# A change to a kernel

A Trainium2 kernel in raw Bass. Each change is traced through the code before it is run; then its result is given, and at the end why.

## The reference

~~~python
import numpy as np
import jax
import jax.numpy as jnp
def _softmax(x, axis=-1):
    return jax.nn.softmax(x, axis=axis)
def _gelu(x):
    return jax.nn.gelu(x, approximate=True)
def _silu(x):
    return jax.nn.silu(x)
def _sigmoid(x):
    return jax.nn.sigmoid(x)
def _layernorm(x, axis=-1, eps=1e-05):
    m = jnp.mean(x, axis=axis, keepdims=True)
    v = jnp.var(x, axis=axis, keepdims=True)
    return (x - m) / jnp.sqrt(v + eps)
def _scatter_add(tgt, idx, src, axis=0):
    return tgt.at[idx].add(src)
def _segment_sum(src, seg, n):
    return jax.ops.segment_sum(src, seg, n)
kernel_name = 'mk_gnn_preln_d2_gnn_r32_5c0507'
def setup_inputs(seed: int=0):
    np.random.seed(seed)
    _w = jnp.asarray
    def _rec_inputs():
        import jax
        import jax.numpy as jnp
        _gk = jax.random.key(seed)
        x = -0.000202 + 1 * jax.random.normal(jax.random.fold_in(_gk, 1), (3125, 64), jnp.float32)
        _s = jax.random.randint(jax.random.fold_in(_gk, 2), (50000,), 0, 3125, jnp.int32)
        _d = jax.random.randint(jax.random.fold_in(_gk, 3), (50000,), 0, 3125, jnp.int32)
        _loop = jnp.arange(3125, dtype=jnp.int32)
        src = jnp.concatenate([_s, _d, _loop])
        dst = jnp.concatenate([_d, _s, _loop])
        _o = jnp.argsort(dst, stable=True)
        src = src[_o]
        dst = dst[_o]
        edge_weight1 = -0.000414295 + 0.999828 * jax.random.normal(jax.random.fold_in(_gk, 13), (103125, 1), jnp.float32)
        return (x, src, dst, edge_weight1)
    x, src, dst, edge_weight1 = _rec_inputs()
    def _L0_gnn_setup():
        import jax, jax.numpy as jnp
        import numpy as np
        N_NODES = 3125
        N_EDGES = 50000
        IN_FEAT = 64
        OUT_FEAT = 64
        key = jax.random.key(seed)
        k1, k2, k3, k4, k5 = jax.random.split(key, 5)
        x = jax.random.normal(k1, (N_NODES, IN_FEAT), dtype=jnp.float32)
        row = jax.random.randint(k2, (N_EDGES,), 0, N_NODES, dtype=jnp.int32)
        col = jax.random.randint(k3, (N_EDGES,), 0, N_NODES, dtype=jnp.int32)
        col = jnp.where(col == row, (col + 1) % N_NODES, col)
        edge_index = jnp.stack([row, col], axis=0)
        W = jax.random.normal(k4, (2, IN_FEAT, OUT_FEAT), dtype=jnp.float32) * 0.05
        b = jax.random.normal(k5, (OUT_FEAT,), dtype=jnp.float32) * 0.05
        return {'x': x, 'edge_index': edge_index, 'W': W, 'b': b}
    _L0_gnn_all = _L0_gnn_setup()
    _L0_gnn_in = {k: v for k, v in _L0_gnn_all.items() if k in ('W', 'b')}
    del _L0_gnn_all
    def _L1_gnn_setup():
        import jax, jax.numpy as jnp
        import numpy as np
        N = 3125
        E = 50000
        H = 64
        T = 2
        def gru_cell(x, h, W_ih_t, W_hh_t, b_ih_t, b_hh_t):
            gi = x @ W_ih_t.T + b_ih_t
            gh = h @ W_hh_t.T + b_hh_t
            ir, iz, inn = jnp.split(gi, 3, axis=1)
            hr, hz, hn = jnp.split(gh, 3, axis=1)
            r = jax.nn.sigmoid(ir + hr)
            z = jax.nn.sigmoid(iz + hz)
            n = jnp.tanh(inn + r * hn)
            return (1.0 - z) * n + z * h
        key = jax.random.key(seed)
        ks = jax.random.split(key, 12)
        hv = jax.random.normal(ks[0], (N, H), dtype=jnp.float32)
        he = jax.random.normal(ks[1], (E, 1), dtype=jnp.float32)
        src = jax.random.randint(ks[2], (E,), 0, N, dtype=jnp.int32)
        dst = jax.random.randint(ks[3], (E,), 0, N, dtype=jnp.int32)
        s_msg = 1.0 / np.sqrt(2 * H + 1)
        W_msg = jax.random.uniform(ks[4], (T, 2 * H, 2 * H + 1), jnp.float32, -s_msg, s_msg)
        b_msg = jax.random.uniform(ks[5], (T, 2 * H), jnp.float32, -s_msg, s_msg)
        s_gru = 1.0 / np.sqrt(H)
        W_ih = jax.random.uniform(ks[6], (T, 3 * H, 2 * H), jnp.float32, -s_gru, s_gru)
        W_hh = jax.random.uniform(ks[7], (T, 3 * H, H), jnp.float32, -s_gru, s_gru)
        b_ih = jax.random.uniform(ks[8], (T, 3 * H), jnp.float32, -s_gru, s_gru)
        b_hh = jax.random.uniform(ks[9], (T, 3 * H), jnp.float32, -s_gru, s_gru)
        return {'hv': hv, 'he': he, 'src': src, 'dst': dst, 'W_msg': W_msg, 'b_msg': b_msg, 'W_ih': W_ih, 'W_hh': W_hh, 'b_ih': b_ih, 'b_hh': b_hh}
    _L1_gnn_all = _L1_gnn_setup()
    _L1_gnn_in = {k: v for k, v in _L1_gnn_all.items() if k in ('W_msg', 'b_msg', 'W_ih', 'W_hh', 'b_ih', 'b_hh')}
    del _L1_gnn_all
    return {'x': x, 'src': src, 'dst': dst, 'edge_weight1': edge_weight1, 'L0_gnn_W': _L0_gnn_in['W'], 'L0_gnn_b': _L0_gnn_in['b'], 'L1_gnn_W_msg': _L1_gnn_in['W_msg'], 'L1_gnn_b_msg': _L1_gnn_in['b_msg'], 'L1_gnn_W_ih': _L1_gnn_in['W_ih'], 'L1_gnn_W_hh': _L1_gnn_in['W_hh'], 'L1_gnn_b_ih': _L1_gnn_in['b_ih'], 'L1_gnn_b_hh': _L1_gnn_in['b_hh']}
def reference(x, src, dst, edge_weight1, L0_gnn_W, L0_gnn_b, L1_gnn_W_msg, L1_gnn_b_msg, L1_gnn_W_ih, L1_gnn_W_hh, L1_gnn_b_ih, L1_gnn_b_hh):
    import jax
    import jax.numpy as jnp
    def _L0_gnn_ref(x, edge_index, W, b):
        import jax, jax.numpy as jnp
        import numpy as np
        N_NODES = 3125
        N_EDGES = 50000
        IN_FEAT = 64
        OUT_FEAT = 64
        row, col = (edge_index[0], edge_index[1])
        ones = jnp.ones((edge_index.shape[1],), dtype=x.dtype)
        deg = jax.ops.segment_sum(ones, row, num_segments=N_NODES)
        dis = jnp.where(deg > 0, jax.lax.rsqrt(jnp.maximum(deg, 1.0)), 0.0)
        w = -(dis[row] * dis[col])
        def prop(h):
            return jax.ops.segment_sum(w[:, None] * h[row], col, num_segments=N_NODES)
        tx0 = x
        tx1 = prop(x)
        out = tx0 @ W[0] + tx1 @ W[1] + b
        return jax.nn.relu(out)
    def _L1_gnn_ref(hv, he, src, dst, W_msg, b_msg, W_ih, W_hh, b_ih, b_hh):
        import jax, jax.numpy as jnp
        import numpy as np
        N = 3125
        E = 50000
        H = 64
        T = 2
        def gru_cell(x, h, W_ih_t, W_hh_t, b_ih_t, b_hh_t):
            gi = x @ W_ih_t.T + b_ih_t
            gh = h @ W_hh_t.T + b_hh_t
            ir, iz, inn = jnp.split(gi, 3, axis=1)
            hr, hz, hn = jnp.split(gh, 3, axis=1)
            r = jax.nn.sigmoid(ir + hr)
            z = jax.nn.sigmoid(iz + hz)
            n = jnp.tanh(inn + r * hn)
            return (1.0 - z) * n + z * h
        n_nodes = hv.shape[0]
        n_rounds = W_msg.shape[0]
        for t in range(n_rounds):
            feat = jnp.concatenate([hv[dst], hv[src], he], axis=1)
            act = feat @ W_msg[t].T + b_msg[t]
            a = jax.ops.segment_sum(act, dst, num_segments=n_nodes)
            hv = gru_cell(a, hv, W_ih[t], W_hh[t], b_ih[t], b_hh[t])
        return hv
    edge_index = jnp.stack([src, dst])
    h = jnp.maximum(_layernorm(x, axis=-1), 0.0)
    x = x + _L0_gnn_ref(h, edge_index, L0_gnn_W, L0_gnn_b)
    h = jnp.maximum(_layernorm(x, axis=-1), 0.0)
    x = x + _L1_gnn_ref(h, edge_weight1, src, dst, L1_gnn_W_msg, L1_gnn_b_msg, L1_gnn_W_ih, L1_gnn_W_hh, L1_gnn_b_ih, L1_gnn_b_hh)
    return x
_drawn_inputs = setup_inputs
def setup_inputs(seed=0):
    import zlib
    import numpy as np
    out = dict(_drawn_inputs(seed))
    spreads = {}
    factors = {'L1_gnn_b_hh': 2.81}
    for name, (base, spread) in spreads.items():
        noise = np.random.default_rng([zlib.crc32(name.encode()), seed]).standard_normal(out[name].shape)
        drawn = base * np.exp(spread * noise) if base else spread * noise
        out[name] = jnp.asarray(drawn.astype(out[name].dtype))
    for name, factor in factors.items():
        out[name] = (out[name] * factor).astype(out[name].dtype)
    return out
~~~

## The kernel

This version passes the check below. Parts that the changes do not touch are left out, as marked.

~~~python
import numpy as np
import concourse.bass as bass
import concourse.mybir as mybir
from concourse.alu_op_type import AluOpType as ALU
F32, BF16, FP16, I32 = mybir.dt.float32, mybir.dt.bfloat16, mybir.dt.float16, mybir.dt.int32
U32 = mybir.dt.uint32
ACT = mybir.ActivationFunctionType
AX = mybir.AxisListType
N, F, E = 3125, 64, 103125
P, NB = 125, 25
EROWS, EP = 125, 825
D = 13
SLOTS = 4
WCAP = 128 * SLOTS
KEYS = D * NB
KPAD = KEYS + 1
NPAIR = -(-N // (2 * D))
PAIRS = 4
TURNS = NPAIR // PAIRS
NW = 2 * NPAIR
NDIF = 5
DC = NW * D
NWT = 256
COUNT_MAX = 256
MAGIC = 1.5 * 2 ** 23
EPS = 1e-5
G, NG = 5, 5
PARTS = 3 * F
SLOT = 256
XW = F + 4
GATES = 4 * F
REC = 4
ACC = F + 2
PH_WORDS = 9010
def build_program(nc, x, src, dst, ew, w0, b0, wmsg, bmsg, wih, whh, bih, bhh, out):
    from contextlib import ExitStack
    ctx = ExitStack()
    sb = lambda name, shape, dt: ctx.enter_context(nc.sbuf_tensor(name, shape, dt))
    sem = lambda name: ctx.enter_context(nc.semaphore(name))
    recs = nc.dram_tensor("edge_records", (E * REC,), F32).ap()
    weight_sums = nc.dram_tensor("weight_sums", (3, DC * NB), F32).ap()
    feat_rows = nc.dram_tensor("feature_rows", (N, F), F32).ap()
    with ctx:
        counts = sb("counts", [128, NB, DC], BF16)
        xs = sb("xs", [P, NB, F], F32)
        state = sb("state", [P, NB, XW], F32)
        ident = sb("ident", [128, 128], F32)
        identb = sb("identb", [128, 128], BF16)
        w01 = sb("w01", [128, F], F32)
        bias0 = sb("bias0", [P, F], F32)
        wc1 = sb("wc1", [128, 2, 3 * F], F32)
        wc2 = sb("wc2", [XW, 2, GATES], F32)
        dis = sb("dis", [P, NB], F32)
        ndis = sb("ndis", [P, NB], F32)
# ... lines 55 to 58 left out
        ps = ctx.enter_context(nc.psum_tensor("ps", [128, 8, 512], F32))
# ... lines 60 to 89 left out
        acc = g_(NB * ACC, parts=P).rearrange("p (b f) -> p b f", f=ACC)
# ... lines 91 to 107 left out
        r_ = Carve(phase[:, :], PH_WORDS)
        parts = [r_((NB * (PARTS + 1) + 1) // 2, dt=BF16)[:, 0:NB * (PARTS + 1)].rearrange(
            "p (b f) -> p b f", f=PARTS + 1) for _ in range(2)]
        x1 = r_(G * 2 * F, parts=P).rearrange("p (b f) -> p b f", f=2 * F)
        x2 = r_(G * XW, parts=P).rearrange("p (b f) -> p b f", f=XW)
        wsums = phase[0:P, r_.at:r_.at + 3 * NB * NB].rearrange("p (k b c) -> p k b c", k=3, b=NB)
        assert 3 * NB * NB <= G * 2 * (P + F)
        xT = r_(G * 2 * P).rearrange("p (b c n) -> p b c n", b=G, c=2)
        rz = r_(G * 2 * F, parts=P).rearrange("p (b f) -> p b f", f=2 * F)
        nn = r_(G * 2 * F, parts=P).rearrange("p (b f) -> p b f", f=2 * F)
        ua = r_(G * F, parts=P).rearrange("p (b f) -> p b f", f=F)
        ub = r_(G * F, parts=P).rearrange("p (b f) -> p b f", f=F)
        stat = r_(4 * G, parts=P).rearrange("p (k b) -> p k b", k=4)
# ... lines 121 to 131 left out
        ps_sum = [ps[:, 3 * k:3 * k + 3, :].rearrange("p a (c f) -> p (a c) f", f=SLOT) for k in range(2)]
        ps_T, ps_G = ps[:, 6, :].rearrange("p (s n) -> p s n", s=4), ps[:, 7, 0:GATES]
# ... lines 134 to 154 left out
        counted = sem("counted")
        state_ready = sem("state_ready")
        sums_ready = sem("sums_ready")
        x1_state, x1_ready = sem("x1_state"), sem("x1_ready")
        trans_done = sem("trans_done")
        trans_out = sem("trans_out")
        gates_done = sem("gates_done")
        gates_out = sem("gates_out")
        tanh_in, tanh_out = sem("tanh_in"), sem("tanh_out")
        var_in, std_out = sem("var_in"), sem("std_out")
        result_ready, stored = sem("result_ready"), sem("stored")
# ... lines 166 to 170 left out
            def link(ins, wait=True):
                count[0] += 1
                ins.then_inc(s, 1)
                if wait:
                    eng.wait_ge(s, count[0])
                return count[0]
# ... lines 177 to 181 left out
        out_v = out.rearrange("(b p) f -> p b f", p=P)
        N_WEIGHTS = 2 + 2 * 7
        def out_count(t, k):
            if isinstance(k, int) and k < 0:
                return out_count(t - 1, k + NB)
            return k + 1 if t == 0 else NB + 2 * NB * (t - 1) + 2 * (k + 1)
        at = {}
        block = ctx.enter_context(nc.Block())
        @block.vector
        def _(v):
# ... lines 192 to 261 left out
            def write_parts(to, gb, source, a):
                hi, mid, lo = (parts[to][0:P, gb, k * F:(k + 1) * F] for k in range(3))
                link(nc.vector.tensor_copy(hi, source))
                link(tt(a, source, hi, ALU.subtract))
                link(nc.vector.tensor_copy(mid, a))
                return tt(lo, a, mid, ALU.subtract)
            def scale_by_degree(fast):
# ... lines 269 to 275 left out
                if not fast:
# ... lines 277 to 279 left out
                for g in range(NG):
                    gb = slice(g * G, (g + 1) * G)
                    link(tt(ub, state[:, gb, 0:F], bc(dis[:, gb], G), ALU.mult))
                    link(write_parts(0, gb, ub, ua))
                for k in range(2):
                    link(nc.vector.memset(parts[k][0:P, :, PARTS:], 1.0))
                at["features", fast] = link.count[0]
            def gathered_sums(k, index, width):
                link(nc.vector.memset(acc[:, :, :], 0.0))
                with v.Fori(0, EP) as r:
                    v.wait_ge(g_in, 48 * (k * EP + r + 1))
                    nc.vector.tensor_copy(g_idf, g_idx[:, index:index + 1]).then_inc(g_hot, 1)
                    v.wait_ge(g_hot, 2 * (k * EP + r) + 1)
                    ts(hot_n, iota_n, g_idf, None, ALU.is_equal).then_inc(g_hot, 1)
                    v.wait_ge(g_summed, k * EP + r + 1)
                    for b in range(4):
                        n = min(7, NB - 7 * b)
                        a = acc[:, 7 * b:7 * b + n, 0:width]
                        s = ps[0:P, b, 0:7 * ACC].rearrange("p (s f) -> p s f", f=ACC)[:, 0:n, 0:width]
                        tt(a, a, s, ALU.add).then_inc(g_added, 1)
                    v.wait_ge(g_added, 4 * (k * EP + r + 1))
            def sums_to_x1(t, g, fast):
                gb = slice(g * G, (g + 1) * G)
                v.wait_ge(x1_state, t * NG + g + 1)
                if fast:
                    v.wait_ge(sums_ready, t * NG + g + 1)
                    s = ps_sum[(t * NG + g) % 2]
                    i = red(ua if t == 0 else x1[:, :, F:], s[0:P, 0:G, 0:PARTS].rearrange("p b (k f) -> p b f k", k=3),
                            AX.X, ALU.add)
                    if t > 0:
                        i.then_inc(x1_ready, 1)
                        return
                    link(i)
                    link(nc.vector.tensor_copy(state[:, gb, F + 1:F + 2], s[0:P, 0:G, PARTS:PARTS + 1]))
                    tt(x1[:, :, F:], ua, bc(ndis[:, gb], G), ALU.mult).then_inc(x1_ready, 1)
                elif t > 0:
                    nc.vector.tensor_copy(x1[:, :, F:], acc[:, gb, 0:F]).then_inc(x1_ready, 1)
                else:
                    link(nc.vector.tensor_copy(state[:, gb, F + 1:F + 2], acc[:, gb, F:F + 1]))
                    link(nc.vector.tensor_copy(state[:, gb, F:F + 1], acc[:, gb, F + 1:F + 2]))
                    tt(x1[:, :, F:], acc[:, gb, 0:F], bc(ndis[:, gb], G), ALU.mult).then_inc(x1_ready, 1)
            def finish_first(g):
                gb = slice(g * G, (g + 1) * G)
                v.wait_ge(gates_out, out_count(0, (g + 1) * G - 1))
                bias = bias0[:, :].unsqueeze(1).broadcast_to([P, G, F])
                link(tt(ua, nn[:, :, 0:F], bias, ALU.add))
                link(stt(xs[:, gb, :], ua, 0.0, xs[:, gb, :], ALU.max, ALU.add))
                link(red(stat[:, 0, :], xs[:, gb, :], AX.X, ALU.add))
                link(ts(stat[:, 1, :], stat[:, 0, :], 1.0 / F, None, ALU.mult))
                link(tt(ua, xs[:, gb, :], bc(stat[:, 1, :], G), ALU.subtract))
                link(tt(ub, ua, ua, ALU.mult))
                link(red(stat[:, 2, :], ub, AX.X, ALU.add))
                ts(stat[:, 2, :], stat[:, 2, :], 1.0 / F, EPS, ALU.mult, ALU.add).then_inc(var_in, 1)
                v.wait_ge(std_out, g + 1)
                link(nc.vector.reciprocal(stat[:, 0, :], stat[:, 3, :]))
                return stt(state[:, gb, 0:F], ua, 0.0, bc(stat[:, 0, :], G), ALU.max, ALU.mult)
            def finish_gru(t, g):
                gb = slice(g * G, (g + 1) * G)
                v.wait_ge(gates_out, out_count(t, (g + 1) * G - 1))
                link(tt(ua, rz[:, :, 0:F], nn[:, :, F:], ALU.mult))
                tt(ua, ua, nn[:, :, 0:F], ALU.add).then_inc(tanh_in, 1)
                v.wait_ge(tanh_out, (t - 1) * NG + g + 1)
                link(tt(ua, state[:, gb, 0:F], ub, ALU.subtract))
                link(tt(ua, ua, rz[:, :, F:], ALU.mult))
                return tt(state[:, gb, 0:F], ua, ub, ALU.add)
            def rounds(t, fast):
                if t == 0 and fast:
                    v.wait_ge(wsum_in, 48)
                    link(red(state[:, :, F:F + 1], wsums.rearrange("p k b c -> p b k c"), AX.XY, ALU.add))
                for g in range(NG + 1):
                    if g < NG:
                        sums_to_x1(t, g, fast)
                    if g == 0:
                        continue
                    gb = slice((g - 1) * G, g * G)
                    i = finish_first(g - 1) if t == 0 else finish_gru(t, g - 1)
                    if t == 2:
                        link(i)
                        tt(xs[:, gb, :], state[:, gb, 0:F], xs[:, gb, :], ALU.add).then_inc(result_ready, 1)
                    elif fast:
                        link(i)
                        i = write_parts((t + 1) % 2, gb, state[:, gb, 0:F], ua)
                    else:
                        link(i)
                        i = nc.vector.tensor_copy(g_rows[:, gb, :], state[:, gb, 0:F])
                    if t < 2:
                        i.then_inc(state_ready, 1)
                        v.wait_ge(state_ready, t * NG + g)
# ... lines 368 to 402 left out
        def _(g):
# ... lines 404 to 428 left out
            def x1_state_half(t, n):
                gb = slice(n * G, (n + 1) * G)
                if t > 0:
                    g.wait_ge(state_ready, (t - 1) * NG + n + 1)
                if t + n > 0:
                    g.wait_ge(trans_done, G * (t * NG + n))
                if t == 0:
                    gp.tensor_copy(x1[:, :, 0:F], state[:, gb, 0:F]).then_inc(x1_state, 1)
                else:
                    link(gp.tensor_copy(x2, state[:, gb, :]))
                    gp.tensor_tensor(x1[:, :, 0:F], state[:, gb, 0:F],
                                     state[:, gb, F + 1:F + 2].broadcast_to([P, G, F]), ALU.mult).then_inc(x1_state, 1)
# ... lines 441 to 482 left out
        def _(a):
# ... lines 484 to 488 left out
            def rounds(fast):
                a.wait_ge(dve, at["degree", fast])
                act(lns[:, 3, :], lns[:, 1, :], ACT.Sqrt).then_inc(actc, 1)
                for t in range(3):
                    for k in range(NB + 1):
                        if k < NB:
                            n, K = k % G, t * NB + k
                            a.wait_ge(trans_done, K + 1)
                            if K >= G:
                                a.wait_ge(gates_done, K - G + 1)
                            nc.scalar.copy(xT[:, n, 0, :], ps_T[:, 0, 0:P]).then_inc(trans_out, 1)
                            if t > 0:
                                nc.scalar.copy(xT[0:XW, n, 1, :], ps_T[0:XW, 1, 0:P]).then_inc(trans_out, 1)
                        if k == 0:
                            continue
                        n, K = (k - 1) % G, t * NB + k - 1
                        a.wait_ge(gates_done, K + 1)
                        if n == 0 and K > 0:
                            if t < 2 or K // G == 2 * NG:
                                a.wait_ge(state_ready, K // G)
                            else:
                                a.wait_ge(result_ready, K // G - 2 * NG)
                        if t == 0:
                            nc.scalar.copy(nn[:, n, 0:F], ps_G[0:P, 0:F]).then_inc(gates_out, 1)
                        else:
                            act(rz[:, n, :], ps_G[0:P, 0:2 * F], ACT.Sigmoid).then_inc(gates_out, 1)
                            nc.scalar.copy(nn[:, n, :], ps_G[0:P, 2 * F:]).then_inc(gates_out, 1)
                        if n == G - 1:
                            if t == 0:
                                a.wait_ge(var_in, K // G + 1)
                                act(stat[:, 3, :], stat[:, 2, :], ACT.Sqrt).then_inc(std_out, 1)
                            else:
                                a.wait_ge(tanh_in, K // G + 1 - NG)
                                act(ub, ua, ACT.Tanh).then_inc(tanh_out, 1)
# ... lines 523 to 559 left out
        def _(pe):
# ... lines 561 to 582 left out
            def after_block(s, t, k):
                if not (t == 0 and isinstance(k, int) and k < 0):
                    pe.wait_ge(s, out_count(t, k))
            def transpose_block(t, g, n):
                if n == 0:
                    pe.wait_ge(x1_ready, t * NG + g + 1)
                after_block(trans_out, t, g * G + n - 1)
                i = nc.tensor.transpose(ps_T[:, 0, 0:P], x1[:, n, :], ident[0:P, 0:P])
                if t > 0:
                    i = nc.tensor.transpose(ps_T[0:XW, 1, 0:P], x2[:, n, :], ident[0:P, 0:P])
                i.then_inc(trans_done, 1)
            def gates_block(t, g, n):
                pe.wait_ge(trans_out, out_count(t, g * G + n))
                after_block(gates_out, t, g * G + n - 1)
                o = ps_G[0:P, :]
                if t == 0:
                    mm(o[:, 0:F], xT[:, n, 0, :], w01[:, :], start=True, stop=True).then_inc(gates_done, 1)
                else:
                    mm(o, xT[0:XW, n, 1, :], wc2[:, t - 1, :], start=True, stop=False, skip_group_check=True)
                    mm(o[:, 0:3 * F], xT[:, n, 0, :], wc1[:, t - 1, :], start=False, stop=True,
                       skip_group_check=True).then_inc(gates_done, 1)
            def group(t, g, odd, main, finish):
                into = ps_sum[(t + odd) % 2]
                width = PARTS + 1 if t == 0 else PARTS
                for n in range(G):
                    if main:
                        if n == 0 and not (t == 0 and isinstance(g, int) and g < 2):
                            pe.wait_ge(x1_ready, t * NG + g - 1)
                        for s in range(NB):
                            last = mm(into[:, n, 0:width], counts[0:P, s, bass.ds((g * G + n) * P, 128)],
                                      parts[t % 2][0:P, s, 0:width], start=(s == 0), stop=(s == NB - 1))
                        if n == G - 1:
                            last.then_inc(sums_ready, 1)
                    if finish:
                        transpose_block(t, g - 1, n)
                        if n > 0:
                            gates_block(t, g - 1, n - 1)
                if finish:
                    gates_block(t, g - 1, G - 1)
            def rounds(t, fast):
                if not fast:
                    for g in range(NG):
                        group(t, g + 1, (g + 1) % 2, False, True)
                    return
                if t == 0:
                    pe.wait_ge(dve, at["features", True])
                else:
                    pe.wait_ge(state_ready, t * NG)
                group(t, 0, 0, True, False)
                with pe.Fori(0, (NG - 1) // 2) as j:
                    group(t, 2 * j + 1, 1, True, True)
                    group(t, 2 * j + 2, 0, True, True)
                group(t, NG, 1, False, True)
            with pe.If(general == 0):
# ... lines 637 to 667 left out
                for t in range(3):
                    rounds(t, True)
            with pe.Else():
                def gathered_sums(k, width):
                    with pe.Fori(0, EP) as r:
                        pe.wait_ge(g_hot, 2 * (k * EP + r + 1))
                        pe.wait_ge(g_in, 48 * (k * EP + r + 1))
                        if k > 0:
                            pe.wait_ge(g_weighed, (k - 1) * EP + r + 1)
                            pe.wait_ge(g_gathered, 16 * ((k - 1) * EP + r + 1))
                        for b in range(NB):
                            last = mm(ps[0:P, b // 7, ACC * (b % 7):ACC * (b % 7) + width], hot_n[:, b * P:(b + 1) * P],
                                      g_msg[:, 0:width], start=True, stop=True)
                        last.then_inc(g_summed, 1)
                gathered_sums(0, 1)
                for t in range(3):
                    gathered_sums(t + 1, ACC)
                    rounds(t, False)
        @block.sync
        def _(sp):
# ... lines 688 to 716 left out
            with sp.If(general == 0):
# ... lines 718 to 727 left out
                def store(i, q, n=2):
                    p, o = PAIRS * i + q, q - n + 1
                    sp.wait_ge(pair_out, 2 * (p + 1))
                    sp.dma_start(weight_sums[:, bass.ds((PAIRS * i + o) * 2 * KEYS, n * 2 * KEYS)],
                                 herows[P:128, o:o + n].rearrange("p q w k -> p (q w k)")).then_inc(wsum_out[q // 2], 16)
                AHEAD = PAIRS - 1
# ... lines 734 to 755 left out
                sp.wait_ge(dve, at["features", True])
# ... lines 757 to 776 left out
            for g in range(NG):
                sp.wait_ge(result_ready, g + 1)
                sp.dma_start(out_v[:, g * G:(g + 1) * G, :], xs[:, g * G:(g + 1) * G, :]).then_inc(stored, 16)
            sp.wait_ge(stored, 16 * NG)
_INS = ["x", "src", "dst", "edge_weight1", "L0_gnn_W", "L0_gnn_b", "L1_gnn_W_msg", "L1_gnn_b_msg",
        "L1_gnn_W_ih", "L1_gnn_W_hh", "L1_gnn_b_ih", "L1_gnn_b_hh"]
def kernel(**inputs):
# ... lines 784 to 787 left out
    for name in _INS:
        a = np.ascontiguousarray(inputs[name])
        arrays[f"in_{name}"] = a
        args.append(nc.dram_tensor(f"in_{name}", a.shape, mybir.dt.from_np(a.dtype), kind="ExternalInput").ap())
    out = nc.dram_tensor("out", (N, F), F32, kind="ExternalOutput").ap()
# ... lines 793 to 795 left out
~~~

## The check

Each version is built for the chip and then run in the instruction-level simulator with its race detector on. The run must end, and the outputs must be finite and agree with the reference within bounds. A version can fail by a data race, a semaphore race, a deadlock, NaN or inf, wrong values, a read of memory that it has not written, or a refusal by the build. The simulator fills memory that was never written with NaN and refuses most reads of bytes that still belong to an earlier tile. The race detector takes semaphore waits and drains, with what follows from them, as order. Queue order serves between TensorE's matmuls and transposes, except in the row-tile case below; on another engine it does not order a compute instruction's write after an earlier compute instruction's read, whatever the distance. It also counts as data races, when nothing orders them, two engines on one PSUM bank and 32-partition quadrant, reads included; two matmuls from different row tiles of one tiling mode into one bank and quadrant; and two Pool instructions in which different Q7 cores both read or both write the same 16 partitions, the cores being counted from each operand's start partition. A wait on an engine's compute instruction covers its earlier compute instructions. Most reads of SBUF or PSUM bytes last written under another tensor's name are refused, padding included.

## Change 1, to the kernel above

~~~diff
--- before.py
+++ after.py
@@ -24,7 +24,8 @@
 COUNT_MAX = 256
 MAGIC = 1.5 * 2 ** 23
 EPS = 1e-5
-G, NG = 5, 5
+GROUPS = [range(0, 4), range(4, 8), range(8, 12), range(12, 16), range(16, 20), range(20, 23), range(23, 25)]
+G, NG = 4, len(GROUPS)
 PARTS = 3 * F
 SLOT = 256
 XW = F + 4
@@ -108,11 +109,12 @@
         r_ = Carve(phase[:, :], PH_WORDS)
         parts = [r_((NB * (PARTS + 1) + 1) // 2, dt=BF16)[:, 0:NB * (PARTS + 1)].rearrange(
             "p (b f) -> p b f", f=PARTS + 1) for _ in range(2)]
-        x1 = r_(G * 2 * F, parts=P).rearrange("p (b f) -> p b f", f=2 * F)
-        x2 = r_(G * XW, parts=P).rearrange("p (b f) -> p b f", f=XW)
+        x1 = [r_(G * 2 * F, parts=P).rearrange("p (b f) -> p b f", f=2 * F) for _ in range(2)]
+        x2 = [r_(G * XW, parts=P).rearrange("p (b f) -> p b f", f=XW) for _ in range(2)]
+        scaled = parts[1].rearrange("p b f -> p (b f)")[0:P, 0:2 * NB * F].bitcast(F32).rearrange("p (b f) -> p b f", f=F)
         wsums = phase[0:P, r_.at:r_.at + 3 * NB * NB].rearrange("p (k b c) -> p k b c", k=3, b=NB)
-        assert 3 * NB * NB <= G * 2 * (P + F)
-        xT = r_(G * 2 * P).rearrange("p (b c n) -> p b c n", b=G, c=2)
+        assert 3 * NB * NB <= 4 * 2 * P + G * 4 * F
+        xT = r_(4 * 2 * P).rearrange("p (b c n) -> p b c n", b=4, c=2)
         rz = r_(G * 2 * F, parts=P).rearrange("p (b f) -> p b f", f=2 * F)
         nn = r_(G * 2 * F, parts=P).rearrange("p (b f) -> p b f", f=2 * F)
         ua = r_(G * F, parts=P).rearrange("p (b f) -> p b f", f=F)
@@ -129,8 +131,9 @@
         ps_deg, ps_misc = ps[:, 4, :], ps[:, 5, :]
         ps_iota = ps[:, 5, 0:P]
         ps_wt = [ps[:, 6, :], ps[:, 7, :]]
-        ps_sum = [ps[:, 3 * k:3 * k + 3, :].rearrange("p a (c f) -> p (a c) f", f=SLOT) for k in range(2)]
-        ps_T, ps_G = ps[:, 6, :].rearrange("p (s n) -> p s n", s=4), ps[:, 7, 0:GATES]
+        ps_sum = [ps[:, 2 * k:2 * k + 2, :].rearrange("p a (c f) -> p (a c) f", f=SLOT) for k in range(2)]
+        ps_T = [ps[:, 4 + k, :].rearrange("p (s n) -> p s n", s=4) for k in range(2)]
+        ps_G = [ps[:, 6 + k, 0:GATES] for k in range(2)]
         tails_set = sem("tails_set")
         dst_in, src_in, wgt_in, x_in = sem("dst_in"), sem("src_in"), sem("wgt_in"), sem("x_in")
         weights_in = sem("weights_in")
@@ -152,6 +155,8 @@
         pair_out = sem("pair_out")
         wsum_out = [sem(f"wsum_out{h}") for h in range(2)]
         wsum_in = sem("wsum_in")
+        scaled_ready = sem("scaled_ready")
+        rounded = sem("rounded")
         counted = sem("counted")
         state_ready = sem("state_ready")
         sums_ready = sem("sums_ready")
@@ -185,6 +190,9 @@
             if isinstance(k, int) and k < 0:
                 return out_count(t - 1, k + NB)
             return k + 1 if t == 0 else NB + 2 * NB * (t - 1) + 2 * (k + 1)
+        def blocks(g):
+            return slice(GROUPS[g][0], GROUPS[g][-1] + 1)
+        halves = [slice(0, 13), slice(13, NB)]
         at = {}
         block = ctx.enter_context(nc.Block())
         @block.vector
@@ -273,16 +281,25 @@
                 link(nc.vector.reciprocal(dis[:, :], lns[:, 3, :]))
                 link(tt(dis[:, :], dis[:, :], lns[:, 2, :], ALU.mult))
                 link(ts(ndis[:, :], dis[:, :], -1.0, None, ALU.mult))
+                if fast:
+                    link(nc.vector.memset(parts[0][0:P, :, PARTS:], 1.0))
                 if not fast:
                     link(tt(g_rows, state[:, :, 0:F], bc(dis[:, :]), ALU.mult))
                     at["features", fast] = link.count[0]
                     return
-                for g in range(NG):
-                    gb = slice(g * G, (g + 1) * G)
-                    link(tt(ub, state[:, gb, 0:F], bc(dis[:, gb], G), ALU.mult))
-                    link(write_parts(0, gb, ub, ua))
-                for k in range(2):
-                    link(nc.vector.memset(parts[k][0:P, :, PARTS:], 1.0))
+                for c in range(2):
+                    gb = halves[c]
+                    tt(scaled[:, gb], state[:, gb, 0:F], bc(dis[:, gb], gb.stop - gb.start), ALU.mult).then_inc(scaled_ready, 1)
+                for k in (1, 2):
+                    for c in range(2):
+                        gb = halves[c]
+                        v.wait_ge(rounded, 2 * (k - 1) + c + 1)
+                        taken = parts[0][0:P, gb, (k - 1) * F:k * F]
+                        if k == 1:
+                            tt(scaled[:, gb], scaled[:, gb], taken, ALU.subtract).then_inc(scaled_ready, 1)
+                        else:
+                            link(tt(parts[0][0:P, gb, 2 * F:PARTS], scaled[:, gb], taken, ALU.subtract))
+                            at["features", fast, c] = link.count[0]
                 at["features", fast] = link.count[0]
             def gathered_sums(k, index, width):
                 link(nc.vector.memset(acc[:, :, :], 0.0))
@@ -299,49 +316,53 @@
                         tt(a, a, s, ALU.add).then_inc(g_added, 1)
                     v.wait_ge(g_added, 4 * (k * EP + r + 1))
             def sums_to_x1(t, g, fast):
-                gb = slice(g * G, (g + 1) * G)
-                v.wait_ge(x1_state, t * NG + g + 1)
+                gb, n, K = blocks(g), len(GROUPS[g]), t * NG + g
+                x = x1[K % 2][:, 0:n, F:]
+                v.wait_ge(x1_state, K + 1)
                 if fast:
-                    v.wait_ge(sums_ready, t * NG + g + 1)
-                    s = ps_sum[(t * NG + g) % 2]
-                    i = red(ua if t == 0 else x1[:, :, F:], s[0:P, 0:G, 0:PARTS].rearrange("p b (k f) -> p b f k", k=3),
+                    v.wait_ge(sums_ready, K + 1)
+                    s = ps_sum[K % 2]
+                    u = ua[:, 0:n]
+                    i = red(u if t == 0 else x, s[0:P, 0:n, 0:PARTS].rearrange("p b (k f) -> p b f k", k=3),
                             AX.X, ALU.add)
                     if t > 0:
                         i.then_inc(x1_ready, 1)
                         return
                     link(i)
-                    link(nc.vector.tensor_copy(state[:, gb, F + 1:F + 2], s[0:P, 0:G, PARTS:PARTS + 1]))
-                    tt(x1[:, :, F:], ua, bc(ndis[:, gb], G), ALU.mult).then_inc(x1_ready, 1)
+                    link(nc.vector.tensor_copy(state[:, gb, F + 1:F + 2], s[0:P, 0:n, PARTS:PARTS + 1]))
+                    tt(x, u, bc(ndis[:, gb], n), ALU.mult).then_inc(x1_ready, 1)
                 elif t > 0:
-                    nc.vector.tensor_copy(x1[:, :, F:], acc[:, gb, 0:F]).then_inc(x1_ready, 1)
+                    nc.vector.tensor_copy(x, acc[:, gb, 0:F]).then_inc(x1_ready, 1)
                 else:
                     link(nc.vector.tensor_copy(state[:, gb, F + 1:F + 2], acc[:, gb, F:F + 1]))
                     link(nc.vector.tensor_copy(state[:, gb, F:F + 1], acc[:, gb, F + 1:F + 2]))
-                    tt(x1[:, :, F:], acc[:, gb, 0:F], bc(ndis[:, gb], G), ALU.mult).then_inc(x1_ready, 1)
+                    tt(x, acc[:, gb, 0:F], bc(ndis[:, gb], n), ALU.mult).then_inc(x1_ready, 1)
             def finish_first(g):
-                gb = slice(g * G, (g + 1) * G)
-                v.wait_ge(gates_out, out_count(0, (g + 1) * G - 1))
-                bias = bias0[:, :].unsqueeze(1).broadcast_to([P, G, F])
-                link(tt(ua, nn[:, :, 0:F], bias, ALU.add))
-                link(stt(xs[:, gb, :], ua, 0.0, xs[:, gb, :], ALU.max, ALU.add))
-                link(red(stat[:, 0, :], xs[:, gb, :], AX.X, ALU.add))
-                link(ts(stat[:, 1, :], stat[:, 0, :], 1.0 / F, None, ALU.mult))
-                link(tt(ua, xs[:, gb, :], bc(stat[:, 1, :], G), ALU.subtract))
-                link(tt(ub, ua, ua, ALU.mult))
-                link(red(stat[:, 2, :], ub, AX.X, ALU.add))
-                ts(stat[:, 2, :], stat[:, 2, :], 1.0 / F, EPS, ALU.mult, ALU.add).then_inc(var_in, 1)
+                gb, n = blocks(g), len(GROUPS[g])
+                v.wait_ge(gates_out, out_count(0, GROUPS[g][-1]))
+                bias = bias0[:, :].unsqueeze(1).broadcast_to([P, n, F])
+                a, b, st = ua[:, 0:n], ub[:, 0:n], stat[:, :, 0:n]
+                link(tt(a, nn[:, 0:n, 0:F], bias, ALU.add))
+                link(stt(xs[:, gb, :], a, 0.0, xs[:, gb, :], ALU.max, ALU.add))
+                link(red(st[:, 0, :], xs[:, gb, :], AX.X, ALU.add))
+                link(ts(st[:, 1, :], st[:, 0, :], 1.0 / F, None, ALU.mult))
+                link(tt(a, xs[:, gb, :], bc(st[:, 1, :], n), ALU.subtract))
+                link(tt(b, a, a, ALU.mult))
+                link(red(st[:, 2, :], b, AX.X, ALU.add))
+                ts(st[:, 2, :], st[:, 2, :], 1.0 / F, EPS, ALU.mult, ALU.add).then_inc(var_in, 1)
                 v.wait_ge(std_out, g + 1)
-                link(nc.vector.reciprocal(stat[:, 0, :], stat[:, 3, :]))
-                return stt(state[:, gb, 0:F], ua, 0.0, bc(stat[:, 0, :], G), ALU.max, ALU.mult)
+                link(nc.vector.reciprocal(st[:, 0, :], st[:, 3, :]))
+                return stt(state[:, gb, 0:F], a, 0.0, bc(st[:, 0, :], n), ALU.max, ALU.mult)
             def finish_gru(t, g):
-                gb = slice(g * G, (g + 1) * G)
-                v.wait_ge(gates_out, out_count(t, (g + 1) * G - 1))
-                link(tt(ua, rz[:, :, 0:F], nn[:, :, F:], ALU.mult))
-                tt(ua, ua, nn[:, :, 0:F], ALU.add).then_inc(tanh_in, 1)
+                gb, n = blocks(g), len(GROUPS[g])
+                v.wait_ge(gates_out, out_count(t, GROUPS[g][-1]))
+                a, b = ua[:, 0:n], ub[:, 0:n]
+                link(tt(a, rz[:, 0:n, 0:F], nn[:, 0:n, F:], ALU.mult))
+                tt(a, a, nn[:, 0:n, 0:F], ALU.add).then_inc(tanh_in, 1)
                 v.wait_ge(tanh_out, (t - 1) * NG + g + 1)
-                link(tt(ua, state[:, gb, 0:F], ub, ALU.subtract))
-                link(tt(ua, ua, rz[:, :, F:], ALU.mult))
-                return tt(state[:, gb, 0:F], ua, ub, ALU.add)
+                link(tt(a, state[:, gb, 0:F], b, ALU.subtract))
+                link(tt(a, a, rz[:, 0:n, F:], ALU.mult))
+                return tt(state[:, gb, 0:F], a, b, ALU.add)
             def rounds(t, fast):
                 if t == 0 and fast:
                     v.wait_ge(wsum_in, 48)
@@ -351,14 +372,14 @@
                         sums_to_x1(t, g, fast)
                     if g == 0:
                         continue
-                    gb = slice((g - 1) * G, g * G)
+                    gb = blocks(g - 1)
                     i = finish_first(g - 1) if t == 0 else finish_gru(t, g - 1)
                     if t == 2:
                         link(i)
                         tt(xs[:, gb, :], state[:, gb, 0:F], xs[:, gb, :], ALU.add).then_inc(result_ready, 1)
                     elif fast:
                         link(i)
-                        i = write_parts((t + 1) % 2, gb, state[:, gb, 0:F], ua)
+                        i = write_parts((t + 1) % 2, gb, state[:, gb, 0:F], ua[:, 0:len(GROUPS[g - 1])])
                     else:
                         link(i)
                         i = nc.vector.tensor_copy(g_rows[:, gb, :], state[:, gb, 0:F])
@@ -427,17 +448,17 @@
             g.wait_ge(starts_ready, 2)
             general = g.value_load(flag_i[0:1, 0:1], min_val=0, max_val=1)
             def x1_state_half(t, n):
-                gb = slice(n * G, (n + 1) * G)
+                gb, size, K = blocks(n), len(GROUPS[n]), t * NG + n
                 if t > 0:
                     g.wait_ge(state_ready, (t - 1) * NG + n + 1)
-                if t + n > 0:
-                    g.wait_ge(trans_done, G * (t * NG + n))
+                if K >= 2:
+                    g.wait_ge(trans_done, NB * ((K - 2) // NG) + GROUPS[(K - 2) % NG][-1] + 1)
                 if t == 0:
-                    gp.tensor_copy(x1[:, :, 0:F], state[:, gb, 0:F]).then_inc(x1_state, 1)
+                    gp.tensor_copy(x1[K % 2][:, 0:size, 0:F], state[:, gb, 0:F]).then_inc(x1_state, 1)
                 else:
-                    link(gp.tensor_copy(x2, state[:, gb, :]))
-                    gp.tensor_tensor(x1[:, :, 0:F], state[:, gb, 0:F],
-                                     state[:, gb, F + 1:F + 2].broadcast_to([P, G, F]), ALU.mult).then_inc(x1_state, 1)
+                    link(gp.tensor_copy(x2[K % 2][:, 0:size], state[:, gb, :]))
+                    gp.tensor_tensor(x1[K % 2][:, 0:size, 0:F], state[:, gb, 0:F],
+                                     state[:, gb, F + 1:F + 2].broadcast_to([P, size, F]), ALU.mult).then_inc(x1_state, 1)
             base = link.count[0]
             with g.If(general == 0):
                 def take(i, q, first=False):
@@ -486,40 +507,54 @@
             act(lns[:, 3, :], lns[:, 2, :], ACT.Sqrt).then_inc(actc, 1)
             a.wait_ge(starts_ready, 2)
             general = a.value_load(flag_i[0:1, 0:1], min_val=0, max_val=1)
+            def transposes_out(t, k):
+                K = t * NB + k
+                a.wait_ge(trans_done, K + 1)
+                if K >= 4:
+                    a.wait_ge(gates_done, K - 3)
+                nc.scalar.copy(xT[:, K % 4, 0, :], ps_T[K % 2][:, 0, 0:P]).then_inc(trans_out, 1)
+                if t > 0:
+                    nc.scalar.copy(xT[0:XW, K % 4, 1, :], ps_T[K % 2][0:XW, 1, 0:P]).then_inc(trans_out, 1)
+            def gates_to_sbuf(t, g, k):
+                n, K = k - GROUPS[g][0], t * NB + k
+                a.wait_ge(gates_done, K + 1)
+                if n == 0 and t * NG + g > 0:
+                    if t < 2 or g == 0:
+                        a.wait_ge(state_ready, t * NG + g)
+                    else:
+                        a.wait_ge(result_ready, g)
+                if t == 0:
+                    nc.scalar.copy(nn[:, n, 0:F], ps_G[K % 2][0:P, 0:F]).then_inc(gates_out, 1)
+                else:
+                    act(rz[:, n, :], ps_G[K % 2][0:P, 0:2 * F], ACT.Sigmoid).then_inc(gates_out, 1)
+                    nc.scalar.copy(nn[:, n, :], ps_G[K % 2][0:P, 2 * F:]).then_inc(gates_out, 1)
+            def group_function(t, g):
+                n = len(GROUPS[g])
+                if t == 0:
+                    a.wait_ge(var_in, g + 1)
+                    act(stat[:, 3, 0:n], stat[:, 2, 0:n], ACT.Sqrt).then_inc(std_out, 1)
+                else:
+                    a.wait_ge(tanh_in, (t - 1) * NG + g + 1)
+                    act(ub[:, 0:n], ua[:, 0:n], ACT.Tanh).then_inc(tanh_out, 1)
             def rounds(fast):
                 a.wait_ge(dve, at["degree", fast])
                 act(lns[:, 3, :], lns[:, 1, :], ACT.Sqrt).then_inc(actc, 1)
+                if fast:
+                    for k in range(2):
+                        for c in range(2):
+                            a.wait_ge(scaled_ready, 2 * k + c + 1)
+                            act(parts[0][0:P, halves[c], k * F:(k + 1) * F], scaled[:, halves[c]], ACT.Copy).then_inc(rounded, 1)
                 for t in range(3):
-                    for k in range(NB + 1):
-                        if k < NB:
-                            n, K = k % G, t * NB + k
-                            a.wait_ge(trans_done, K + 1)
-                            if K >= G:
-                                a.wait_ge(gates_done, K - G + 1)
-                            nc.scalar.copy(xT[:, n, 0, :], ps_T[:, 0, 0:P]).then_inc(trans_out, 1)
-                            if t > 0:
-                                nc.scalar.copy(xT[0:XW, n, 1, :], ps_T[0:XW, 1, 0:P]).then_inc(trans_out, 1)
-                        if k == 0:
-                            continue
-                        n, K = (k - 1) % G, t * NB + k - 1
-                        a.wait_ge(gates_done, K + 1)
-                        if n == 0 and K > 0:
-                            if t < 2 or K // G == 2 * NG:
-                                a.wait_ge(state_ready, K // G)
-                            else:
-                                a.wait_ge(result_ready, K // G - 2 * NG)
-                        if t == 0:
-                            nc.scalar.copy(nn[:, n, 0:F], ps_G[0:P, 0:F]).then_inc(gates_out, 1)
-                        else:
-                            act(rz[:, n, :], ps_G[0:P, 0:2 * F], ACT.Sigmoid).then_inc(gates_out, 1)
-                            nc.scalar.copy(nn[:, n, :], ps_G[0:P, 2 * F:]).then_inc(gates_out, 1)
-                        if n == G - 1:
-                            if t == 0:
-                                a.wait_ge(var_in, K // G + 1)
-                                act(stat[:, 3, :], stat[:, 2, :], ACT.Sqrt).then_inc(std_out, 1)
-                            else:
-                                a.wait_ge(tanh_in, K // G + 1 - NG)
-                                act(ub, ua, ACT.Tanh).then_inc(tanh_out, 1)
+                    for g in range(NG):
+                        for n, k in enumerate(GROUPS[g]):
+                            transposes_out(t, k)
+                            if k > 0:
+                                last = GROUPS[g - (n == 0)][-1]
+                                gates_to_sbuf(t, g - (n == 0), k - 1)
+                                if k - 1 == last:
+                                    group_function(t, g - 1)
+                    gates_to_sbuf(t, NG - 1, NB - 1)
+                    group_function(t, NG - 1)
             with a.If(general == 0):
                 a.wait_ge(tables_made, 4)
                 act(ps_iota, iota_s[:, 0:P], ACT.Copy).then_inc(iota_ready, 1)
@@ -581,58 +616,74 @@
             pe.wait_ge(starts_ready, 2)
             general = pe.value_load(flag_i[0:1, 0:1], min_val=0, max_val=1)
             def after_block(s, t, k):
-                if not (t == 0 and isinstance(k, int) and k < 0):
+                if not (t == 0 and k < 0):
                     pe.wait_ge(s, out_count(t, k))
-            def transpose_block(t, g, n):
+            def transpose_block(t, k):
+                g = [k in blocks_of for blocks_of in GROUPS].index(True)
+                n, K = k - GROUPS[g][0], t * NG + g
                 if n == 0:
-                    pe.wait_ge(x1_ready, t * NG + g + 1)
-                after_block(trans_out, t, g * G + n - 1)
-                i = nc.tensor.transpose(ps_T[:, 0, 0:P], x1[:, n, :], ident[0:P, 0:P])
+                    pe.wait_ge(x1_ready, K + 1)
+                after_block(trans_out, t, k - 2)
+                into = ps_T[(t * NB + k) % 2]
+                i = nc.tensor.transpose(into[:, 0, 0:P], x1[K % 2][:, n, :], ident[0:P, 0:P])
                 if t > 0:
-                    i = nc.tensor.transpose(ps_T[0:XW, 1, 0:P], x2[:, n, :], ident[0:P, 0:P])
+                    i = nc.tensor.transpose(into[0:XW, 1, 0:P], x2[K % 2][:, n, :], ident[0:P, 0:P])
                 i.then_inc(trans_done, 1)
-            def gates_block(t, g, n):
-                pe.wait_ge(trans_out, out_count(t, g * G + n))
-                after_block(gates_out, t, g * G + n - 1)
-                o = ps_G[0:P, :]
+            def gates_block(t, k):
+                pe.wait_ge(trans_out, out_count(t, k))
+                after_block(gates_out, t, k - 2)
+                K = t * NB + k
+                o, x = ps_G[K % 2][0:P, :], xT[:, K % 4]
                 if t == 0:
-                    mm(o[:, 0:F], xT[:, n, 0, :], w01[:, :], start=True, stop=True).then_inc(gates_done, 1)
+                    mm(o[:, 0:F], x[:, 0, :], w01[:, :], start=True, stop=True).then_inc(gates_done, 1)
                 else:
-                    mm(o, xT[0:XW, n, 1, :], wc2[:, t - 1, :], start=True, stop=False, skip_group_check=True)
-                    mm(o[:, 0:3 * F], xT[:, n, 0, :], wc1[:, t - 1, :], start=False, stop=True,
+                    mm(o, x[0:XW, 1, :], wc2[:, t - 1, :], start=True, stop=False, skip_group_check=True)
+                    mm(o[:, 0:3 * F], x[:, 0, :], wc1[:, t - 1, :], start=False, stop=True,
                        skip_group_check=True).then_inc(gates_done, 1)
-            def group(t, g, odd, main, finish):
-                into = ps_sum[(t + odd) % 2]
-                width = PARTS + 1 if t == 0 else PARTS
-                for n in range(G):
-                    if main:
-                        if n == 0 and not (t == 0 and isinstance(g, int) and g < 2):
-                            pe.wait_ge(x1_ready, t * NG + g - 1)
-                        for s in range(NB):
-                            last = mm(into[:, n, 0:width], counts[0:P, s, bass.ds((g * G + n) * P, 128)],
-                                      parts[t % 2][0:P, s, 0:width], start=(s == 0), stop=(s == NB - 1))
-                        if n == G - 1:
-                            last.then_inc(sums_ready, 1)
-                    if finish:
-                        transpose_block(t, g - 1, n)
-                        if n > 0:
-                            gates_block(t, g - 1, n - 1)
-                if finish:
-                    gates_block(t, g - 1, G - 1)
-            def rounds(t, fast):
-                if not fast:
-                    for g in range(NG):
-                        group(t, g + 1, (g + 1) % 2, False, True)
-                    return
+            def step(t, k):
+                transpose_block(t, k)
+                if k > 0:
+                    gates_block(t, k - 1)
+            def sums(t, g, k, sources):
+                for s in sources:
+                    width = PARTS + 1 if t == 0 else PARTS
+                    last = mm(ps_sum[(t * NG + g) % 2][:, k - GROUPS[g][0], 0:width], counts[0:P, s, k * P:k * P + 128],
+                              parts[t % 2][0:P, s, 0:width], start=(s == 0), stop=(s == NB - 1), skip_group_check=True)
+                if k == GROUPS[g][-1] and sources[-1] == NB - 1:
+                    last.then_inc(sums_ready, 1)
+            def first_group(t):
+                if t > 0:
+                    pe.wait_ge(x1_ready, t * NG - 1)
+                    pe.wait_ge(state_ready, t * NG - 2)
+                else:
+                    pe.wait_ge(dve, at["features", True, 0])
+                known = range(0, GROUPS[NG - 2][0]) if t > 0 else range(0, halves[1].start)
+                tail = GROUPS[NG - 1]
+                for n, k in enumerate(GROUPS[0]):
+                    sums(t, 0, k, known)
+                    if t > 0 and n < len(tail):
+                        step(t - 1, tail[n])
+                    if t > 0 and n == len(tail):
+                        gates_block(t - 1, NB - 1)
                 if t == 0:
                     pe.wait_ge(dve, at["features", True])
-                else:
-                    pe.wait_ge(state_ready, t * NG)
-                group(t, 0, 0, True, False)
-                with pe.Fori(0, (NG - 1) // 2) as j:
-                    group(t, 2 * j + 1, 1, True, True)
-                    group(t, 2 * j + 2, 0, True, True)
-                group(t, NG, 1, False, True)
+                    for k in GROUPS[0]:
+                        sums(t, 0, k, range(halves[1].start, NB))
+                    return
+                for g in (NG - 2, NG - 1):
+                    pe.wait_ge(state_ready, (t - 1) * NG + g + 1)
+                    for k in GROUPS[0]:
+                        sums(t, 0, k, GROUPS[g])
+            def other_group(t, g):
+                if t * NG + g >= 2:
+                    pe.wait_ge(x1_ready, t * NG + g - 1)
+                before = GROUPS[g - 1]
+                for n, k in enumerate(GROUPS[g]):
+                    sums(t, g, k, range(NB))
+                    if n < len(before):
+                        step(t, before[n])
+                for k in before[len(GROUPS[g]):]:
+                    step(t, k)
             with pe.If(general == 0):
                 pe.wait_ge(tails_set, 4)
                 mm(ps_deg[:, 0:KEYS], identb[:, :], zeros[:, 0:KEYS], start=True, stop=False, skip_group_check=True)
@@ -666,7 +717,12 @@
                 mm(ps_deg[:, 0:KEYS], identb[:, :], zeros[:, 0:KEYS], start=False, stop=True,
                    skip_group_check=True).then_inc(counted, 1)
                 for t in range(3):
-                    rounds(t, True)
+                    first_group(t)
+                    for g in range(1, NG):
+                        other_group(t, g)
+                for k in GROUPS[NG - 1]:
+                    step(2, k)
+                gates_block(2, NB - 1)
             with pe.Else():
                 def gathered_sums(k, width):
                     with pe.Fori(0, EP) as r:
@@ -682,7 +738,9 @@
                 gathered_sums(0, 1)
                 for t in range(3):
                     gathered_sums(t + 1, ACC)
-                    rounds(t, False)
+                    for k in range(NB):
+                        step(t, k)
+                    gates_block(t, NB - 1)
         @block.sync
         def _(sp):
             sp.wait_ge(tails_set, 1)
@@ -753,7 +811,7 @@
                     store(p // PAIRS, p % PAIRS + n - 1, n=n)
                 for h in range(2):
                     sp.wait_ge(wsum_out[h], 16 * (TURNS + (NPAIR % PAIRS > 2 * h)))
-                sp.wait_ge(dve, at["features", True])
+                sp.wait_ge(counted, 1)
                 for k in range(3):
                     sp.dma_start(wsums[:, k], weight_sums[k, 0:N * NB].rearrange("(b p c) -> p b c", p=P, c=NB)
                                  ).then_inc(wsum_in, 16)
@@ -776,7 +834,7 @@
                         sp.dma_start(g_wgt, ew[bass.ds(r * P, P), :]).then_inc(g_in, 16)
             for g in range(NG):
                 sp.wait_ge(result_ready, g + 1)
-                sp.dma_start(out_v[:, g * G:(g + 1) * G, :], xs[:, g * G:(g + 1) * G, :]).then_inc(stored, 16)
+                sp.dma_start(out_v[:, blocks(g), :], xs[:, blocks(g), :]).then_inc(stored, 16)
             sp.wait_ge(stored, 16 * NG)
 _INS = ["x", "src", "dst", "edge_weight1", "L0_gnn_W", "L0_gnn_b", "L1_gnn_W_msg", "L1_gnn_b_msg",
         "L1_gnn_W_ih", "L1_gnn_W_hh", "L1_gnn_b_ih", "L1_gnn_b_hh"]
~~~

### Trace

1. Hunks in order.
   - `GROUPS` splits 25 blocks as 4,4,4,4,4,3,2; `G, NG = 4, 7`.
   - `x1`, `x2` become pairs; `scaled` is an F32 view of `parts[1]`; `xT` is a ring of 4.
   - `ps_sum` takes banks 0-1 and 2-3, `ps_T` banks 4 and 5, `ps_G` banks 6 and 7.
   - New semaphores are `scaled_ready` and `rounded`; `blocks` and `halves` are added.
   - `scale_by_degree`: Vector and Scalar share the three-part split; the ones memset covers only `parts[0]`.
   - `sums_to_x1`, `finish_first`, `finish_gru`, `rounds`: sizes by group.
   - Pool `x1_state_half`: wait two groups back.
   - Scalar: loop restated by group. TensorE: `step`, `sums`, `first_group`, `other_group`.
   - Sync: `wsums` load waits on `counted`; output stores by `blocks`.

2. Space in `phase`, in words: parts 2·2413 = 4826; x1 1024 and x2 544 give 6394; xT 1000 gives 7394; rz and nn 512 each give 8418; ua and ub 256 each give 8930; stat 16 gives 8946. `PH_WORDS` is 9010. `wsums` needs 1875 words, and xT+rz+nn hold 2024. This fits.

3. Does the `scaled` alias clash with `parts[1]`? It uses 3200 of 4825 bf16 elements. Scalar copies half c after `scaled_ready` 1, 2; Vector subtracts in place after `rounded` 1, 2, so that read is finished. Scalar's second pass waits for 3, 4, and Vector's final subtraction for `rounded` 3, 4. Each semaphore has one incrementing engine. `write_parts(1, ...)` comes later on Vector, after these waits. The missing ones column of `parts[1]` is not read, since `width` is `PARTS` for t=1. The handoff closes.

4. Is the `wsums` load safe on `counted` alone? Printed users of its bytes (xT, rz, nn) come later: Vector's `red(state[:, :, F:F + 1], wsums...)` is linked before any `x1_ready`, which precedes the first transpose and the first xT copy. Stores of `herows` are covered by `wsum_out`. The earlier users of `phase` in `evacuate`, `differences` and `pair` are left out, so nothing is claimed from them.

5. Are the ping-pong buffers guarded? Transpose k waits `out_count(t, k-2)`, and k=-2 at t>0 maps to block 23 of the former round. Scalar's xT slot K%4 waits `gates_done` K-3, so block K-4 has been consumed. Pool at K=2 waits `trans_done` 4, the last block of group 0; at K=7 it waits 23, the last of group 5. Vector's half of x1 follows `x1_state`. `ps_sum` at K=7 is slot 1, last used by K=5; `x1_ready` ≥ 6 covers Vector's read. These close.

6. Can the round boundary deadlock? `first_group(1)` waits `x1_ready` 6 and `state_ready` 5. State 4 needs gates 19, which `step(0,20)` issues in `other_group(0,6)`. Then n=0 and n=1 step blocks 23 and 24, and n=2 issues gates 24. The later waits for `state_ready` 6 and 7 come after that, so Scalar and Vector can supply them. The final two steps and gates follow the last group. No cycle appears.

7. Next, the split sums. In `first_group(0)`, `known` is `range(0, 13)` and `for n, k in enumerate(GROUPS[0]): sums(t, 0, k, known)` runs for k=0..3. Only afterwards does a second loop run `range(13, 25)` for each k. `sums` uses `start=(s == 0), stop=(s == NB - 1), skip_group_check=True`. The output is `ps_sum[0][:, n, 0:193]`. `SLOT` is 256 fp32, so slots n=0 and n=1 share bank 0, and n=2 and n=3 share bank 1. The `counts` slice has 128 columns, so all four quadrants are written.

8. What do the bits do on these trips? The Trainium skill's PSUM page says that a first matmul clears the written-bits of the whole 2 KiB bank on the quadrants written, not only of its own columns. It also says that two groups open at once in the same bank and quadrant cannot both use it.
   - k=0: s=0 starts, s=1..12 add; columns 0-192 of bank 0 hold 13 sources, bits set.
   - k=1: s=0 starts in columns 256-448 of the same bank; the bits of columns 0-192 are cleared, data kept.
   - k=2 and k=3 repeat this in bank 1.
   - Second loop, k=0, s=13: `start=False`, bit clear, so it overwrites. Sources 14..24 then add.
   - k=1, s=13: its bits are still set, since no start came after, so it accumulates properly.
   Blocks 0 and 2 therefore lose sources 0..12.

9. Could anything restore the bits or make the halves independent? Only TensorE changes the bits, and between the two loops at t=0 stands just `pe.wait_ge(dve, at["features", True])`. The check that might object is turned off by `skip_group_check=True`. The before-version finished all 25 sources of a block before starting the next slot, so its earlier slots were closed when the bits were cleared. The kernel's own `ps_deg` scheme, one start over the region followed by `start=False`, avoids the problem; this code does not follow it.

10. Rounds 1 and 2 repeat it: `known` is 0..19, then groups 5 and 6 bring sources 20..22 and 23..24. For blocks 0 and 2, s=20 overwrites the sum of 0..19, leaving five sources of 25. `other_group` runs `range(NB)` per slot without interruption and is right. The interleaved transposes and gates use banks 4-7 and leave banks 0-3 alone.

11. Effect: the reduced sums for blocks 0 and 2, with 250 nodes, miss about half of the neighbours at t=0 and about four fifths later. The degree column `F + 1` in `state` is also short, so it scales x1 wrongly. Values stay finite: the overwritten data are ordinary sums. Sums over roughly 33 edges lose far more than rounding, and the error spreads along edges in the next rounds.

12. Remaining places: Scalar's bf16 write into `parts[0]` and the transposes into fp32 PSUM are legal forms. The general branch uses banks 0-3 for sums and 4-7 for the rest, with the same waits as step 5. Weighing: no race, deadlock or space fault shows in the printed lines, while the cleared bits in banks 0 and 1 act on every schedule and raise no error. The forecast is finite, wrong outputs.

Verdict before the run: it gives wrong values (chance of passing: 5 in 100).

### Result

The version gave wrong values.

~~~text
output 0 (3125, 64): relative error 1.264e-01 (under 2e-2 is asked for); farthest at (61, 62): 4.039739608764648 for 8.779510498046875
~~~

## Trying a fix

Steps 7 to 10 of the trace found this fault. The farthest element (61, 62), 4.04 for 8.78, is node 61 of block 0, one of the blocks robbed of sources, and 1.264e-01 is the spread error. A repair must clear each bank only once per group.

~~~diff
--- before.py
+++ after.py
@@ -649,5 +649,6 @@
                     width = PARTS + 1 if t == 0 else PARTS
                     last = mm(ps_sum[(t * NG + g) % 2][:, k - GROUPS[g][0], 0:width], counts[0:P, s, k * P:k * P + 128],
-                              parts[t % 2][0:P, s, 0:width], start=(s == 0), stop=(s == NB - 1), skip_group_check=True)
+                              parts[t % 2][0:P, s, 0:width], start=(s == 0 and (k - GROUPS[g][0]) % 2 == 0),
+                              stop=(s == NB - 1), skip_group_check=True)
                 if k == GROUPS[g][-1] and sources[-1] == NB - 1:
                     last.then_inc(sums_ready, 1)
~~~

The even slot's first matmul clears its bank on all four quadrants. The odd slot's source 0 comes later, finds clear bits in its own columns and overwrites; every later source adds, also after the split. Groups of 4, 3 and 2 blocks all open a bank with an even slot. Waits, counts and space stay as they were. The risk is a second value fault or race that the first one hid, most likely in lines left out. Chance of passing: 90 in 100.

The patched version passed the check.

The pass confirms that opening a bank only at even slots cures the lost sources, in the simulator; the patched version was not run on a chip. It gives up no wait, overlap or split of the change. "A repair must clear each bank only once per group" is too strong: a second start harms only a sum still open beside it, and `other_group`, which runs each block's 25 sources without a break, was right with two starts in each bank that holds two blocks.

## Why change 1 failed

The rule is on the Trainium skill's PSUM page: a first matmul clears the written-bits of the whole 2 KiB bank on its quadrants, keeping the data, and a later matmul without that flag overwrites where a bit is clear.

In the kernel before the change `start=(s == 0)` was safe because each block ran all 25 sources before the next slot started. A chip would give wrong sums too, without an error, by the page's measurements; not run here.

The trace in hindsight. Step 8 decided it, and step 10 holds for the later rounds. The recounts hold: 8946 words of 9010, `wsums` 1875 against 2024, `trans_done` 4 and 23, five sources of 25 left in later rounds. The patched version keeps the buffers, the waits and the handoff through `scaled`, and its pass bears out what steps 3, 5 and 6 found, for the simulator. Step 4 left open the users of `phase` in left-out lines; the pass supports it there. The run brought out no second fault.

To carry over. When a change splits one accumulation into several passes over slots that share a PSUM bank, list every start in that bank between a slot's first and last matmul, because each clears the bits of all slots there on the quadrants it writes.
